# A change to a kernel

A Trainium2 kernel in raw Bass. Each change is traced through the code before it is run; then its result is given, and at the end why.

## The inputs

From the reference program:

~~~python
kernel_name = 'mk_gnn_preln_d4_gnn_r32_1f10a5'
~~~

The reference program's inputs, by name, type and shape:

~~~text
x: float32 [3125, 32]
src: int32 [53125]
dst: int32 [53125]
edge_attr_16: float32 [53125, 16]
edge_type_20: int32 [53125]
L0_gnn_V1: float32 [8, 32, 32]
L0_gnn_a1: float32 [20, 8]
L0_gnn_loop1: float32 [32, 32]
L0_gnn_b1: float32 [32]
L0_gnn_V2: float32 [8, 32, 32]
L0_gnn_a2: float32 [20, 8]
L0_gnn_loop2: float32 [32, 32]
L0_gnn_b2: float32 [32]
L2_gnn_W1f: float32 [80, 64]
L2_gnn_b1f: float32 [64]
L2_gnn_W2f: float32 [64, 32]
L2_gnn_b2f: float32 [32]
L2_gnn_W1b: float32 [80, 64]
L2_gnn_b1b: float32 [64]
L2_gnn_W2b: float32 [64, 32]
L2_gnn_b2b: float32 [32]
L2_gnn_W1n: float32 [64, 64]
L2_gnn_b1n: float32 [64]
L2_gnn_W2n: float32 [64, 32]
L2_gnn_b2n: float32 [32]
L3_gnn_Wq: float32 [32, 32]
L3_gnn_Wk: float32 [32, 32]
L3_gnn_Wv: float32 [32, 32]
L3_gnn_Wo: float32 [32, 32]
~~~

## The kernel

This version passes the check below. Parts that the changes do not touch are left out, as marked.

~~~python
from contextlib import ExitStack
import concourse.bass as bass
from concourse import mybir
ALU = mybir.AluOpType
ACT = mybir.ActivationFunctionType
F32 = mybir.dt.float32
BF16 = mybir.dt.bfloat16
F16 = mybir.dt.float16
I32 = mybir.dt.int32
U32 = mybir.dt.uint32
AX_X = mybir.AxisListType.X
P = 128
N = 3125
# ... lines 14 to 16 left out
F = 32
FE = 16
HID = 64
HEADS, DH = 4, 8
LN_EPS = 1e-5
NB = (N + P - 1) // P
NP_ = NB * P
LAST = N - (NB - 1) * P
EP = P
EC = (E + P - 1) // P
FULL = EC - 1
REST = E - P * FULL
G = 8
BUFS = 5
T = ((E - NB) // P + NB + BUFS * G - 1) // (BUFS * G) * (BUFS * G)
# ... lines 32 to 38 stand in the diff
class Steps:
    def __init__(self, eng, sem, base=0):
        self.eng, self.sem, self.base, self.count = eng, sem, base, 0
    def done(self, instruction):
        instruction.then_inc(self.sem, 1)
        self.count += 1
        self.eng.wait_ge(self.sem, self.base + self.count)
def pipeline(eng, rounds, step, lag):
    for i in range(rounds):
        for k in range(BUFS):
            step(i, k)
    for k in range(lag):
# ... lines 51 to 57 left out
def load_aligned(eng, unused, regs, table, first):
    before = first % 4
    eng.load(unused[0:before] + regs, table[:, first - before:first + len(regs)])
# ... lines 61 to 68 left out
def build(nc, a, out):
    ctx = ExitStack()
    def sb(stack, name, shape, dt=F32):
        return stack.enter_context(nc.sbuf_tensor(name, shape, dt))
    def ps(stack, name, shape, dt=F32):
        return stack.enter_context(nc.psum_tensor(name, shape, dt))
    taken = []
    def sem(stack, name):
        taken.append(stack.enter_context(nc.semaphore(name)))
        return taken[-1]
    def clear_semaphores():
        with nc.Block() as block:
            @block.gpsimd
            def _(pool):
                numbers = sorted(x.num for x in taken)
                first = numbers[0]
                for n, following in zip(numbers, numbers[1:] + [None]):
                    if following != n + 1:
                        pool.sem_clear(range(first, n + 1))
                        first = following
        taken.clear()
    with ctx:
# ... lines 91 to 98 left out
        s = {
            "ident": sb(ctx, "ident", [P, P]),
# ... lines 101 to 111 left out
            "dcol": sb(ctx, "dst_columns", [1, 2, T], I32),
            "last_tile": sb(ctx, "last_tiles", [1, NB], I32),
# ... lines 114 to 118 left out
            "end": sb(ctx, "block_ends", [P, T]),
# ... lines 120 to 124 left out
        with ExitStack() as with_records:
            s["rec"] = sb(with_records, "records", [P, T, REC])
            with ExitStack() as first:
                s["idx_msg"] = sb(first, "message_indices", [P, T], U32)
                s["w_term"] = sb(first, "w_rel_term", [F, R, F])
                second = relation_weights(a, s, sb, sem, first, 2)
# ... lines 131 to 133 left out
            with ExitStack() as st:
                front, parts = flow_front(nc, a, s, sb, sem, st)
                sum_layer(nc, a, s, d, sb, ps, sem, parts)
                flow_layer(nc, a, s, d, sb, ps, sem, front)
        clear_semaphores()
        attention_layer(nc, a, s, d, out, sb, ps, sem)
def nodes_in(sp, tile, dram, signal):
    sp.dma_start(tile[:, 0:(NB - 1) * F].rearrange("p (b f) -> p b f", f=F),
                 dram[0:(NB - 1) * P, :].rearrange("(b p) f -> p b f", p=P)).then_inc(signal, 16)
    sp.dma_start(tile[0:LAST, (NB - 1) * F:NB * F], dram[(NB - 1) * P:N, :]).then_inc(signal, 16)
def sort_edges(nc, a, s, d, sb, ps, sem, second):
    with ExitStack() as st:
        stage = sb(st, "stage", [EP, EC, REC])
        dst = sb(st, "dst_in", [EP, EC], I32)
        src = sb(st, "src_in", [EP, EC], I32)
        typ = s["dstl"][:].bitcast(I32)[:, 0:EC]
        row = sb(st, "sorted_row", [EP, EC], U32)
# ... lines 151 to 153 left out
        with ExitStack() as st2:
# ... lines 155 to 157 left out
            tmp, tmp2 = (s[n][:].bitcast(I32)[:, 0:EC] for n in ("end", "keep"))
# ... lines 159 to 162 left out
            toti = sb(st2, "total_counts_int", [EP, NB], I32)
# ... lines 164 to 183 left out
            with nc.Block() as block:
                @block.sync
                def _(sp):
# ... lines 187 to 203 left out
                    sp.dma_start(d["sorted"][0:T * P, :].rearrange("(p t) w -> p (t w)", p=P),
                                 s["rec"][:].rearrange("p t w -> p (t w)")).then_inc(pads, 16)
# ... lines 206 to 208 left out
                def _(pool):
                    pool.memset(s["ident"][:], 0.0).then_inc(consts, 1)
# ... lines 211 to 222 left out
                    for m in (s["ident"], s["identb"]):
# ... lines 224 to 227 left out
                    pool.memset(s["rec"][:], 0.0).then_inc(recs, 1)
                    pool.wait_ge(recs, 1)
                    pool.memset(s["rec"][:, :, DSTL:DSTL + 1], -1.0).then_inc(recs, 1)
                @block.scalar
                def _(act):
                    act.wait_ge(staged, 96)
                    act.copy(stage[:, :, SRC], src[:]).then_inc(records_staged, 1)
                    act.copy(stage[:, :, TYPE], typ[:]).then_inc(records_staged, 1)
                @block.vector
                def _(dve):
# ... lines 238 to 274 left out
                    dve.tensor_scalar(past, tno, uptoc[:, 0:1], None, ALU.is_ge).then_inc(tmap, 1)
# ... lines 276 to 301 left out
                def _(pe):
# ... lines 303 to 305 left out
                    pe.matmul(pcnt[:, NB:2 * NB], below[0:EP, :], cnt[:], start=False, stop=True,
                              skip_group_check=True).then_inc(counts_ready, 1)
# ... lines 308 to 313 left out
        with ExitStack() as st2:
            sent = s["moved"]["sort"]
            front = table_stage(nc, a, s, d, sb, ps, sem, st2, 1, W, w_ready)
# ... lines 317 to 343 left out
def block_limits(s, sb, ps, sem, st):
    dblk = sb(st, "tile_blocks", [1, T])
    edge = sb(st, "block_edges", [1, 2 * T])
    po = [ps(st, f"p_limits{i}", [P, BANK]) for i in range(2)]
    vs, ready, rep = (sem(st, f"limits_{n}") for n in ("steps", "ready", "replicated"))
# ... lines 349 to 357 left out
        dve.tensor_copy(s["end"][:], po[1][:, 0:T])
        dve.tensor_scalar(s["keep"][:], s["begin"][:], 0.0, None, ALU.is_equal)
        dve.tensor_copy(s["anyt"][:], po[0][:, T:T + NB])
    def pe_part(pe):
        pe.wait_ge(ready, 1)
        pe.matmul(po[0][:, 0:T], s["ones"][0:1, :], edge[:, 0:T], start=True, stop=True)
        pe.matmul(po[0][:, T:T + NB], s["ones"][0:1, :], s["any_tile"][:], start=False, stop=True,
                  skip_group_check=True)
        pe.matmul(po[1][:, 0:T], s["ones"][0:1, :], edge[:, T:2 * T], start=True, stop=True).then_inc(rep, 1)
    return {"dve": dve_part, "pe": pe_part}
PARTS = 4
PT_ = T // PARTS
assert PT_ * PARTS == T and PT_ % 11 == 0
def edge_indices(s, d, sb, sem, st):
    f = sb(st, "index_scratch", [P, T])
    back = [sem(st, f"records_back{c}") for c in range(PARTS)]
    vs, ready = (sem(st, f"index_{n}") for n in ("steps", "ready"))
    def sp_part(sp):
        rows = d["sorted"][0:T * P, :].rearrange("(p t) w -> p t w", p=P)
        for c in range(PARTS):
            sl = slice(c * PT_, (c + 1) * PT_)
            sp.dma_start(s["rec"][:, sl, :].rearrange("p t w -> p (t w)"), rows[:, sl, :].rearrange("p t w -> p (t w)"))\
                .then_inc(back[c], 16)
    def dve_part(dve):
        v = Steps(dve, vs)
        for c in range(PARTS):
            sl = slice(c * PT_, (c + 1) * PT_)
            dve.wait_ge(back[c], 16)
            v.done(dve.tensor_scalar(f[:, sl], s["rec"][:, sl, SRC], float(R), None, ALU.mult))
            dve.tensor_tensor(s["idx_msg"][:, sl], f[:, sl], s["rec"][:, sl, TYPE], ALU.add).then_inc(ready, 1)
# ... lines 388 to 393 left out
def norm_vector(dve, s, v, ln_var, ln_std):
# ... lines 395 to 402 left out
    dve.tensor_scalar(stat[:, 1, :], stat[:, 0, :], 1.0 / F, LN_EPS, ALU.mult, ALU.add).then_inc(ln_var, 1)
    dve.wait_ge(ln_std, 1)
    v.done(dve.reciprocal(stat[:, 3, :], stat[:, 2, :]))
    v.done(dve.scalar_tensor_tensor(out=h3, in0=c3, scalar=0.0, in1=bc(3), op0=ALU.max, op1=ALU.mult))
def norm_scalar(act, s, ln_var, ln_std):
    act.wait_ge(ln_var, 1)
    act.activation(s["stat"][:, 2, :], s["stat"][:, 1, :], ACT.Sqrt).then_inc(ln_std, 1)
def transpose_nodes(pe, s, pt, h_ready, turned, taken):
    pe.wait_ge(h_ready, 1)
    for c in range((NB + 3) // 4):
        if c >= 2:
            pe.wait_ge(taken, c - 1)
# ... lines 415 to 417 left out
        last.then_inc(turned, 1)
def copy_transposed(eng, copy, s, pt, turned, taken):
    for c in range((NB + 3) // 4):
        n = min(4 * P, NP_ - 4 * P * c)
        eng.wait_ge(turned, c + 1)
        copy(s["hT"][0:F, 4 * P * c:4 * P * c + n], pt[c % 2][0:F, 0:n]).then_inc(taken, 1)
TURNS = (NB + 3) // 4
def relation_weights(a, s, sb, sem, st, layer):
    V = sb(st, f"basis{layer}", [F, NBASIS, F])
    coef = sb(st, f"coef{layer}", [F, R * NBASIS])
    W = sb(st, f"w_rel{layer}", [F, R, F])
    Wt = s["w_term"]
    w_in, wstep, w_ready = (sem(st, f"{n}{layer}") for n in ("w_in", "wsteps", "w_ready"))
    def load(sp):
        sp.dma_start(V[:], a[f"L0_gnn_V{layer}"].rearrange("b i o -> i b o")).then_inc(w_in, 16)
        sp.dma_start(coef[:], a[f"L0_gnn_a{layer}"].rearrange("(z r) b -> z (r b)", z=1)
                     .to_broadcast([F, R * NBASIS])).then_inc(w_in, 16)
    def make(eng):
        w = Steps(eng, wstep)
        eng.wait_ge(w_in, 32)
# ... lines 438 to 447 left out
def table_stage(nc, a, s, d, sb, ps, sem, st, layer, W, w_ready):
# ... lines 449 to 451 left out
    py = [[ps(st, f"p_message{layer}{i}{j}", [P, BANK]) for j in range(2)] for i in range(2)]
    x_in, x_zeroed = (sem(st, f"{n}{layer}") for n in ("x_in", "x_zeroed"))
    h_ready, vs, ln_var, ln_std = (sem(st, f"{n}{layer}") for n in ("h_ready", "vsteps", "ln_var", "ln_std"))
    turned, taken, made = (sem(st, f"{n}{layer}") for n in ("turned", "taken", "messages_made"))
# ... lines 456 to 468 left out
    def dve_part(dve, beside=lambda b: None):
# ... lines 470 to 475 left out
        dve.sem_inc(h_ready, 1)
# ... lines 477 to 483 left out
    def act_part(act, beside=lambda b: None):
        if layer == 1:
            norm_scalar(act, s, ln_var, ln_std)
        for b in range(NB):
# ... lines 488 to 490 left out
            act.copy(y[b % 2][:, half:2 * half], py[b % 2][1][:, 0:half]).then_inc(got[1], 1)
            beside(b)
    def pe_part(pe):
        transpose_nodes(pe, s, pt, h_ready, turned, taken)
        pe.wait_ge(taken, TURNS)
# ... lines 496 to 512 left out
CHUNKS = (T + P - 1) // P
FIFTHS = 5
def edge_rows(s, d, sb, sem, st, pt):
    srcf = sb(st, "source_centred", [P, T])
    typf = sb(st, "type_float", [P, T])
    turned = [sb(st, f"{n}_turned", [P, CHUNKS, P], F16) for n in ("src", "type")]
    ready, done, copied, out = (sem(st, f"edge_rows_{n}") for n in ("ready", "done", "copied", "out"))
    def dve_part(dve):
        dve.tensor_scalar(srcf[:], s["rec"][:, :, SRC], float(-MIDDLE), None, ALU.add).then_inc(ready, 1)
        dve.tensor_copy(typf[:], s["rec"][:, :, TYPE]).then_inc(ready, 1)
# ... lines 523 to 536 left out
    def sp_part(sp):
        full = T // P
        for i, n in enumerate(("src_rows", "type_rows")):
            sp.wait_ge(copied, i + 1)
            sp.dma_start(d[n][0:full * P, :].rearrange("(c p) e -> p c e", p=P),
                         turned[i][:, 0:full, :]).then_inc(out, 16)
            sp.dma_start(d[n][full * P:T, :], turned[i][0:T - full * P, full, :]).then_inc(out, 16)
        sp.wait_ge(out, 64)
    return {"dve": dve_part, "pe": pe_part, "sp": sp_part}
def add_up_pass(nc, a, s, d, sb, ps, sem, k, init, finish):
    name = f"rel{k}"
    with ExitStack() as st:
        acc = ps(st, f"{name}_acc", [P, 2 * BANK])
        parts = init(st, acc)
        with ExitStack() as st1:
# ... lines 552 to 579 left out
            with nc.Block() as block:
# ... lines 581 to 692 left out
                def _(act):
                    for g in range(RGROUPS):
# ... lines 695 to 697 left out
                        act.copy(gT[g % 2][:], pp[g % 2][0:3 * F, 0:RW]).then_inc(pick_taken, 1)
# ... lines 699 to 704 left out
                def _(pe):
# ... lines 706 to 710 left out
                    def add(g, t, rhs):
# ... lines 712 to 766 left out
def clear_acc(pe, s, zeros, banks):
    for bank in banks:
        pe.matmul(bank, s["identb"][0:1, :], zeros[0:1, :].bitcast(BF16)[:, 0:BANK], start=True, stop=True,
                  skip_group_check=True)
def relational_layers(nc, a, s, d, sb, ps, sem, second):
# ... lines 772 to 787 left out
    def after_first(st, acc):
        with ExitStack() as st2:
            front = table_stage(nc, a, s, d, sb, ps, sem, st2, 2, W, w_ready)
            with nc.Block() as block:
                @block.vector
                def _(dve):
# ... lines 794 to 796 left out
                    front["dve"](dve)
                block.sync(front["sp"])
                block.scalar(front["act"])
                block.tensor(front["pe"])
# ... lines 801 to 805 left out
def residual_norm(nc, s, d, sb, ps, sem, tag, acc):
    with ExitStack() as st:
        vs, ln_var, ln_std, h_ready, h_out = (sem(st, f"{n}_{tag}") for n in
                                              ("res_steps", "ln_var", "ln_std", "h_ready", "h_out"))
        with nc.Block() as block:
            @block.vector
            def _(dve):
                v = Steps(dve, vs)
                v.done(dve.tensor_tensor(s["x"][:], acc[:, 0:NB * F], s["x"][:], ALU.add))
                norm_vector(dve, s, v, ln_var, ln_std)
                dve.sem_inc(h_ready, 1)
            @block.scalar
            def _(act):
                norm_scalar(act, s, ln_var, ln_std)
            @block.sync
            def _(sp):
                sp.wait_ge(h_ready, 1)
                sp.dma_start(d["nodes"].rearrange("(b p) f -> p b f", p=P),
                             s["h"][:].rearrange("p (b f) -> p b f", f=F)).then_inc(h_out, 16)
                sp.wait_ge(h_out, 16)
def sum_layer(nc, a, s, d, sb, ps, sem, more):
# ... lines 827 to 829 left out
    GT = G - PT
    with ExitStack() as st:
        zeros = sb(st, "sum_zeros", [1, BANK])
# ... lines 833 to 835 left out
        zeroed, vs = (sem(st, f"sum_{n}") for n in ("zeroed", "steps"))
        with ExitStack() as st2:
# ... lines 838 to 842 left out
            turned = [sb(st2, f"sum_picked_turned{b}", [3 * F, PT * P], BF16) for b in range(2)]
# ... lines 844 to 853 left out
            with nc.Block() as block:
# ... lines 855 to 877 left out
                def _(dve):
                    v = Steps(dve, vs)
                    dve.memset(zeros[:], 0.0).then_inc(zeroed, 1)
# ... lines 881 to 886 left out
                    def onehots(out, first, n):
                        return dve.tensor_tensor(out, lanes[:].unsqueeze(1).to_broadcast([P, n, P]),
                                                 s["dstl"][:, first:first + n].unsqueeze(2).to_broadcast([P, n, P]),
                                                 ALU.is_equal)
                    def sources(g, lo, hi):
                        for c in range(lo, hi):
# ... lines 893 to 895 left out
                    for g in range(rounds * bufs):
# ... lines 897 to 900 left out
                        for n in range(FIFTHS):
# ... lines 902 to 904 left out
                            if n < FIFTHS - 2:
                                lo, hi = (x * GT // (FIFTHS - 2) for x in (n, n + 1))
                                onehots(hot[b][:, lo:hi, :], g * G + lo, hi - lo)
# ... lines 908 to 912 left out
                def _(act):
                    for g in range(rounds * bufs):
# ... lines 915 to 917 left out
                        act.copy(turned[g % 2][:], pp[g % 2][0:3 * F, 0:PT * P]).then_inc(pick_taken, 1)
# ... lines 919 to 921 left out
                        act.copy(picked[g % 2][:], pt[:, 0:PT * 3 * F]).then_inc(turn_taken, 1)
                @block.tensor
                def _(pe):
                    pe.wait_ge(zeroed, 2)
                    clear_acc(pe, s, zeros, [acc[:, 0:BANK], acc[:, BANK:2 * BANK]])
                    regs = [[pe.alloc_register(f"sum_col{i}{t}") for t in range(G)] for i in range(3)]
                    unused = [pe.alloc_register(f"sum_unused{i}") for i in range(3)]
                    def add(g, t, hot, rhs):
                        col = pe.snap(regs[g % 3][t], min_val=0, max_val=(NB - 1) * F)
                        for x in rhs:
                            last = pe.matmul(acc[:, bass.ds(col, F)], hot, x, start=False, stop=True,
                                             skip_group_check=True)
# ... lines 934 to 943 left out
                    def gathered_rows(g):
# ... lines 945 to 947 left out
                        for t in range(GT):
                            last = add(g, t, hot[b][:, t, :], [rows[b][:, t, :]])
                        last.then_inc(rows_used, 1)
                    def turn(g):
                        pe.wait_ge(pick_taken, g + 1)
                        if g >= 1:
                            pe.wait_ge(turn_taken, g)
                        for t in range(PT):
                            last = pe.transpose(pt[:, t * 3 * F:(t + 1) * 3 * F], turned[g % 2][:, t * P:(t + 1) * P],
                                                s["identb"][0:3 * F, 0:3 * F])
                        last.then_inc(turn_done, 1)
                    def picked_rows(g):
                        pe.wait_ge(hot_ready, g + 1)
                        pe.wait_ge(turn_taken, g + 1)
                        for t in range(PT):
                            last = add(g, GT + t, hotb[g % bufs][:, t, :],
# ... lines 964 to 967 left out
                    for g in range(groups):
                        if g + 1 < groups:
                            pick(g + 1)
                        turn(g)
                        if g >= 1:
                            picked_rows(g - 1)
                        if g == groups - 1:
                            picked_rows(g)
                        gathered_rows(g)
            residual_norm(nc, s, d, sb, ps, sem, "b", acc)
def to_row(ap):
    return ap.rearrange("(z f) -> z f", z=1)
XW = 2 * F + FE + 1
def flow_front(nc, a, s, sb, sem, st):
    f = {
# ... lines 983 to 1000 stand in the diff
        w1f, w1b = a["L2_gnn_W1f"], a["L2_gnn_W1b"]
        for rows, frm, bwd in ((0, F, 0), (F, 0, F)):
            sp.dma_start(W1[rows:rows + F, 0:HID], w1f[frm:frm + F, :]).then_inc(w_in, 16)
            sp.dma_start(W1[rows:rows + F, HID:2 * HID], w1b[bwd:bwd + F, :]).then_inc(w_in, 16)
        sp.dma_start(W1[2 * F:2 * F + FE, 0:HID], w1f[2 * F:2 * F + FE, :]).then_inc(w_in, 16)
        sp.dma_start(W1[2 * F:2 * F + FE, HID:2 * HID], w1b[2 * F:2 * F + FE, :]).then_inc(w_in, 16)
        sp.dma_start(W1[XW - 1:XW, 0:HID], to_row(a["L2_gnn_b1f"])).then_inc(w_in, 16)
# ... lines 1008 to 1037 stand in the diff
                  allow_small_or_imprecise_dtypes=True).then_inc(const, 1)
    return f, {"sp": sp_part, "dve": dve_part, "pool": pool_part}
def flow_layer(nc, a, s, d, sb, ps, sem, front):
    G = 4
# ... lines 1042 to 1049 stand in the diff
        with ExitStack() as st2:
            hot = [sb(st2, f"flow_onehot{b}", [P, G, P], BF16) for b in range(BUFS)]
            X = [sb(st2, f"flow_x{b}", [P, G, XW]) for b in range(BUFS)]
            OT = sb(st2, "flow_onehot_turned", [P, G, P], BF16)
            hs = sb(st2, "flow_h_stack", [P, NB, 3, F], BF16)
            XT = sb(st2, "flow_x_turned", [XW, G * P])
            H = sb(st2, "flow_hidden", [2 * HID, G * P])
            M = [sb(st2, f"flow_messages{b}", [P, 3, G, 2 * F]) for b in range(BUFS)]
            S = [sb(st2, f"flow_by_q{b}", [P, G, 3, 4 * F], BF16) for b in range(BUFS)]
            J = [sb(st2, f"flow_onehot_j{b}", [P, G, QJ], BF16) for b in range(BUFS)]
            pOT = ps(st2, "p_onehot_turned", [P, 2 * BANK], BF16)
            pXT = ps(st2, "p_x_turned", [P, BANK])
            pH = ps(st2, "p_hidden", [P, BANK])
            pQ = ps(st2, "p_dst_rows", [P, BANK])
            (h_parts, vs, hot_ready, used, ot_done, ot_copied, q_done, q_copied, ea_copied, xt_done,
             xt_copied, h_done, hid_ready, m_done, ms, msg_ready, m_taken) = (
                sem(st2, f"flow_{n}") for n in
                ("h_parts", "steps", "hot_ready", "used", "ot_done", "ot_copied", "q_done",
                 "q_copied", "ea_copied", "xt_done", "xt_copied", "h_done", "hid_ready", "m_done", "mstep",
                 "msg_ready", "m_taken"))
            gathered = s["moved"]["flow"]
            with nc.Block() as block:
# ... lines 1072 to 1082 left out
                def _(dve):
                    v = Steps(dve, vs)
# ... lines 1085 to 1096 left out
                    def source_onehot(g, b, t):
                        dve.tensor_scalar(J[b][:, t, :], iotaj[:], srcj[:, bass.ds(g * G + t, 1)], None, ALU.is_equal)
                    def destinations(i, g, b):
                        dve.wait_ge(xt_done, g + 1)
                        dve.wait_ge(q_done, g + 1)
                        dve.tensor_reduce(X[b][:, :, F:2 * F], pQ[:, 0:3 * G * F]
                                          .rearrange("p (t k f) -> p t f k", k=3, f=F), AX_X, ALU.add)\
                            .then_inc(q_copied, 1)
                    def messages(i, g, b):
                        dve.wait_ge(m_done, g + 1)
                        dve.tensor_tensor(M[b][:, 0], pH[:, 0:2 * G * F].rearrange("p (t f) -> p t f", f=2 * F),
                                          b2[:].unsqueeze(1).to_broadcast([P, G, 2 * F]), ALU.add).then_inc(m_taken, 1)
# ... lines 1109 to 1120 left out
                        for k in range(3):
                            if k == 2:
                                dve.wait_ge(ms, g * MS + MS)
                            last = dve.tensor_tensor(
                                S[b][:, :, k, :].rearrange("p t (q f) -> p t q f", q=4),
                                top(M[b][:, k])[:, :, F:2 * F].unsqueeze(2).to_broadcast([P, G, 4, F]),
                                qm[:, bass.ds(g * G, G), :].unsqueeze(3).to_broadcast([P, G, 4, F]), ALU.mult)
# ... lines 1128 to 1135 left out
                def _(act):
                    def edges(i, g, b):
                        act.wait_ge(xt_done, g + 1)
                        act.copy(X[b][:, :, 2 * F:XW], s["rec"][:, bass.ds(g * G, G), 0:FE + 1]).then_inc(ea_copied, 1)
                    def onehots(i, g, b):
                        act.wait_ge(ot_done, g + 1)
                        act.copy(OT[:].rearrange("p t e -> p (t e)"), pOT[:, 0:G * P]).then_inc(ot_copied, 1)
                    def hidden(i, g, b):
                        act.wait_ge(h_done, g + 1)
                        act.activation(H[:], pH[:], ACT.Relu).then_inc(hid_ready, 1)
                    def inputs(i, g, b):
                        act.wait_ge(xt_done, g + 1 + BUFS)
                        act.copy(XT[:], pXT[0:XW, :]).then_inc(xt_copied, 1)
                    def step(i, k):
                        stage(onehots, i, k, 0)
                        stage(hidden, i, k, 1)
# ... lines 1152 to 1155 left out
                def _(pe):
# ... lines 1157 to 1172 left out
                    def turn_inputs(i, g, b):
# ... lines 1174 to 1176 left out
                        for t in range(G):
                            last = pe.transpose(pXT[0:XW, t * P:(t + 1) * P], X[b][:, t, :], s["ident"][:])
                        last.then_inc(xt_done, 1)
                    def first_products(i, g, b):
                        pe.wait_ge(xt_copied, g + 1)
                        pe.wait_ge(m_taken, g + 1)
                        pe.matmul(pH[:], W1[:], XT[:], start=True, stop=True).then_inc(h_done, 1)
                    def second_products(i, g, b):
                        pe.wait_ge(hid_ready, g + 1)
                        for t in range(G):
                            last = pe.matmul(pH[:, 2 * t * F:2 * (t + 1) * F], H[:, t * P:(t + 1) * P], W2[:],
                                             start=True, stop=True)
                        last.then_inc(m_done, 1)
                    def add_up(i, g, b, products):
                        if products[0] == 0:
                            pe.wait_ge(msg_ready, g + 1)
                        for n in products:
                            t, k = divmod(n, 3)
                            pe.matmul(accF[:, bass.ds(cols[b, t], F)], hot[b][:, t, :], top(M[b][:])[:, k, t, 0:F],
                                      start=False, stop=True, skip_group_check=True)
                            for lo, hi in ((0, BANK), (BANK, QJ)):
                                last = pe.matmul(accB[:, lo:hi], S[b][:, t, k, :],
                                                 J[b][:, t, lo:hi], start=False, stop=True, skip_group_check=True)
# ... lines 1200 to 1202 left out
                    pe.sem_inc(used, BUFS)
                    pe.sem_inc(xt_done, BUFS)
                    pe.sem_inc(m_taken, 1)
                    clear_acc(pe, s, zeros, [x[:, i * BANK:(i + 1) * BANK] for x in (accF, accB) for i in range(2)])
                    def step(i, k):
                        stage(turn_onehots, i, k, 0)
                        stage(first_products, i, k, 1)
                        stage(add_up, i, k, 3, (0, 1, 2))
                        stage(second_products, i, k, 1)
                        stage(pick_destinations, i, k, 0)
                        stage(add_up, i, k, 3, (3, 4, 5, 6, 7, 8, 9))
                        stage(turn_inputs, i, k, 0)
# ... lines 1215 to 1252 stand in the diff
                        act.activation(HT[0:HID, 4 * P * c:4 * P * c + n], po[0:HID, (c % 2) * BANK:(c % 2) * BANK + n],
                                       ACT.Relu, bias=bn1[:, 0:1]).then_inc(h_ready, 1)
                    norm_scalar(act, s, ln_var, ln_std)
                @block.gpsimd
                def _(pool):
# ... lines 1258 to 1287 stand in the diff
                        last = pe.matmul(po[:, b * F:(b + 1) * F], HT[:, b * P:(b + 1) * P], Wn2[:],
                                         start=True, stop=True)
                    last.then_inc(o_done, 1)
def attention_layer(nc, a, s, d, out, sb, ps, sem):
    with ExitStack() as st:
        q = sb(st, "att_q_parts", [P, 3, NB * F])
        Wo = sb(st, "att_wo", [F, F])
        tmax = sb(st, "tile_max", [P, T, HEADS])
        O = sb(st, "tile_sums", [P, T, OW])
        pick = sb(st, "att_pick", [3 * G * HEADS, G, P], BF16)
        only = sb(st, "att_head_rows", [3 * G * HEADS, HEADS])
        negb = sb(st, "att_mask_bias", [P, 1])
        w_in = sem(st, "att_weights_in")
        with ExitStack() as st2:
# ... lines 1302 to 1307 left out
            turned, taken, q_done, q_taken, kv_out, kv_taken, h_ready, pre = (
                sem(st2, f"att_{n}") for n in
                ("turned", "taken", "qkv_done", "q_taken", "kv_out", "kv_taken", "h_ready", "prepared"))
            with nc.Block() as block:
# ... lines 1312 to 1326 left out
                def _(sp):
                    for i, n in enumerate(("Wq", "Wk", "Wv")):
                        sp.dma_start(Wp[:, i * F:(i + 1) * F], a[f"L3_gnn_{n}"]).then_inc(w_in, 16)
                    sp.dma_start(Wo[:], a["L3_gnn_Wo"]).then_inc(w_in, 16)
                    sp.wait_ge(kv_taken, TURNS)
# ... lines 1332 to 1335 left out
                def _(dve):
                    dve.sem_inc(h_ready, 1)
                    copy_transposed(dve, dve.tensor_copy, s, pt, turned, taken)
                    for c in range(TURNS):
# ... lines 1340 to 1344 left out
                        dve.tensor_scalar(q[:, 0, 4 * F * c:4 * F * c + F * n].rearrange("p (b f) -> p b f", b=n),
                                          pp[c % 2][:, 0:3 * F * n].rearrange("p (b f) -> p b f", b=n)[:, :, 0:F],
                                          float(DH) ** -0.5, None, ALU.mult).then_inc(q_taken, 1)
                    dve.wait_ge(q_taken, TURNS)
# ... lines 1349 to 1351 left out
                    dve.tensor_reduce(only[:], heads[:], AX_X, ALU.add)
                @block.tensor
                def _(pe):
                    transpose_nodes(pe, s, pt, h_ready, turned, taken)
                    pe.wait_ge(taken, TURNS)
                    pe.wait_ge(w_in, 64)
                    for c in range(TURNS):
# ... lines 1359 to 1365 left out
        with ExitStack() as st2:
# ... lines 1367 to 1384 left out
            (indexed, hot_ready, go, ot_done, ot_copied, q_done, vs, parts_ready, parts_turned, parts_copied,
             score_done, max_ready, rows_done, gap_ready, e_ready, msg_ready, o_done, o_copied, max_kept, go_pe,
             tparts_ready, mparts_ready, ts, mst, row_ready) = (
                sem(st2, f"attp_{n}") for n in
                ("indexed", "hot_ready", "waits", "ot_done", "ot_copied", "q_done", "steps", "parts_ready",
                 "parts_turned", "parts_copied", "score_done", "max_ready", "rows_done", "gap_ready", "e_ready",
                 "msg_ready", "o_done", "o_copied", "max_kept", "tensor_waits",
# ... lines 1392 to 1394 left out
            with nc.Block() as block:
# ... lines 1396 to 1407 left out
                def _(dve):
# ... lines 1409 to 1411 left out
                    def onehots(i, g, b):
                        dve.wait_ge(o_done, g + 1)
# ... lines 1414 to 1417 left out
                    def scores(i, g, b):
                        v = Steps(dve, vs, g * VS)
                        dve.wait_ge(gathered[b], i * (16 * G) + 16 * G)
                        dve.wait_ge(q_done, g + 1)
                        v.done(dve.tensor_tensor(prod[:], pQ[:, 0:G * F].rearrange("p (t f) -> p t f", f=F),
                                                 KV[b][:, :, 0:F], ALU.mult))
                        v.done(dve.tensor_reduce(sc[b][:, 0].rearrange("p t h -> p (t h)"),
                                                 prod[:].rearrange("p t (h e) -> p (t h) e", e=DH), AX_X, ALU.add))
# ... lines 1426 to 1437 left out
                    def gaps(i, g, b):
                        dve.wait_ge(rows_done, g + 1)
                        dve.tensor_reduce(rowmax[:], pO[:, 0:3 * G * HEADS]
                                          .rearrange("p (t k h) -> p t h k", k=3, h=HEADS), AX_X, ALU.add)\
# ... lines 1442 to 1444 left out
                    def messages(i, g, b):
                        dve.wait_ge(e_ready, g + 1)
                        v = Steps(dve, mst, g * 2)
                        v.done(dve.tensor_tensor(msg[b][:, 0, :, 0:F].rearrange("p t (h e) -> p t h e", e=DH),
                                                 KV[b][:, :, F:2 * F].rearrange("p t (h e) -> p t h e", e=DH),
                                                 msg[b][:, 0, :, F:OW].unsqueeze(3).to_broadcast([P, G, HEADS, DH]),
                                                 ALU.mult))
# ... lines 1452 to 1463 left out
                def _(act):
                    def masks(i, g, b):
                        act.wait_ge(ot_done, g + 1)
                        flat = lambda x: x[:].rearrange("p t e -> p (t e)")
                        act.copy(flat(OT[b]), pOT[:]).then_inc(ot_copied, 1)
# ... lines 1469 to 1479 left out
                    def keep_maxima(i, g, b):
                        act.wait_ge(max_ready, g * G + G + PR)
                        act.copy(tmax[:, bass.ds(g * G, G), :], tm[b][:, 0]).then_inc(max_kept, 1)
                    def keep_sums(i, g, b):
                        act.wait_ge(o_done, g + 1 + BUFS)
# ... lines 1485 to 1495 left out
                def _(pe):
# ... lines 1497 to 1535 left out
                    def add_up(i, g, b):
# ... lines 1537 to 1541 left out
                        last.then_inc(o_done, 1)
                    pe.sem_inc(o_done, BUFS)
# ... lines 1544 to 1559 left out
        with ExitStack() as st2:
            begin, end, keep, anyt = (s[n] for n in ("begin", "end", "keep", "anyt"))
# ... lines 1562 to 1569 left out
            po = ps(st2, "p_att_out", [P, 2 * BANK])
            vs, gap, wexp, att_ready, turned, taken, o_done, x_ready, x_out = (
                sem(st2, f"join_{n}") for n in ("steps", "gap_ready", "exp_ready",
# ... lines 1573 to 1575 left out
            with nc.Block() as block:
                @block.vector
                def _(dve):
# ... lines 1579 to 1610 left out
                    for c in range(TURNS):
                        n = min(4, NB - 4 * c) * P
                        dve.wait_ge(turned, c + 1)
                        dve.tensor_copy(aT[:, 4 * P * c:4 * P * c + n], pt[c % 2][0:F, 0:n]).then_inc(taken, 1)
                    dve.wait_ge(o_done, 1)
                    dve.tensor_tensor(s["x"][:], po[:, 0:NB * F], s["x"][:], ALU.add).then_inc(x_ready, 1)
# ... lines 1617 to 1621 left out
                def _(pe):
                    def outputs(c):
                        pe.wait_ge(taken, c + 1)
# ... lines 1625 to 1629 left out
                    for c in range(TURNS):
                        if c >= 2:
                            pe.wait_ge(taken, c - 1)
# ... lines 1633 to 1635 left out
                        last.then_inc(turned, 1)
                        if c >= 1:
                            outputs(c - 1)
                    outputs(TURNS - 1).then_inc(o_done, 1)
                @block.sync
                def _(sp):
                    sp.wait_ge(x_ready, 1)
                    sp.dma_start(out[0:(NB - 1) * P, :].rearrange("(b p) f -> p b f", p=P),
                                 s["x"][:, 0:(NB - 1) * F].rearrange("p (b f) -> p b f", f=F)).then_inc(x_out, 16)
                    sp.dma_start(out[(NB - 1) * P:N, :], s["x"][0:LAST, (NB - 1) * F:NB * F]).then_inc(x_out, 16)
# ... lines 1646 to 1658 left out
        array = np.ascontiguousarray(inputs[name])
# ... lines 1660 to 1664 left out
~~~

## The check

Each version is built for the chip and then run in the instruction-level simulator with its race detector on. The run must end, and the outputs must be finite and agree with the reference within bounds. A version can fail by a data race, a semaphore race, a deadlock, NaN or inf, wrong values, a read of memory that it has not written, or a refusal by the build. The simulator fills memory that was never written with NaN and refuses most reads of bytes that still belong to an earlier tile. The race detector takes semaphore waits and drains, with what follows from them, as order. Queue order serves between TensorE's matmuls and transposes, except in the row-tile case below; on another engine it does not order a compute instruction's write after an earlier compute instruction's read, whatever the distance. It also counts as data races, when nothing orders them, two engines on one PSUM bank and 32-partition quadrant, reads included; two matmuls from different row tiles of one tiling mode into one bank and quadrant; and two Pool instructions in which different Q7 cores both read or both write the same 16 partitions, the cores being counted from each operand's start partition. A wait on an engine's compute instruction covers its earlier compute instructions. Most reads of SBUF or PSUM bytes last written under another tensor's name are refused, padding included.

## Change 1, to the kernel above

~~~diff
--- before.py
+++ after.py
@@ -32,7 +32,7 @@
 ROUNDS = T // G // BUFS
 ONE, DSTL, SRC, TYPE, REC = FE, FE + 1, FE + 2, FE + 3, FE + 4
 SB = 4
-QJ = (NB // 4) * P + LAST
+QJ = (N + 3) // 4
 NEG = -1.0e30
 OW = F + HEADS
 BANK = 512
@@ -983,18 +983,17 @@
         "W1": sb(st, "flow_w1", [XW, 2 * HID]),
         "W2": sb(st, "flow_w2", [2 * HID, 2 * F]),
         "b2": sb(st, "flow_b2", [P, 2 * F]),
-        "Wn1": sb(st, "node_w1", [2 * F, HID]),
+        "Wn1": sb(st, "node_w1", [F, HID]),
+        "Wn1b": sb(st, "node_w1_backward", [P, HID]),
         "bn1": sb(st, "node_b1", [HID, 1]),
         "Wn2": sb(st, "node_w2", [HID + 1, F]),
-        "total": sb(st, "flow_total", [P, NB, 2 * F]),
+        "total": sb(st, "flow_total", [P, NB, F]),
         "zeros": sb(st, "flow_zeros", [1, BANK]),
         "iotaj": sb(st, "iota_j", [P, QJ], F16),
         "srcj": sb(st, "source_j", [P, T]),
         "qm": sb(st, "source_q_mask", [P, T, 4], BF16),
     }
-    si = sb(st, "source_int", [P, T], I32)
-    si2 = sb(st, "source_int2", [P, T], I32)
-    sf = sb(st, "source_q", [P, T])
+    sf = [sb(st, f"source_q{i}", [P, T]) for i in range(3)]
     w_in, w_zero, steps, const = (sem(st, f"flow_{n}") for n in ("weights_in", "w2_zeroed", "front_steps", "iota_made"))
     def sp_part(sp):
         W1, W2, b2 = f["W1"], f["W2"], f["b2"]
@@ -1008,30 +1007,30 @@
         sp.dma_start(W1[XW - 1:XW, HID:2 * HID], to_row(a["L2_gnn_b1b"])).then_inc(w_in, 16)
         sp.dma_start(b2[:, 0:F], to_row(a["L2_gnn_b2f"]).to_broadcast([P, F])).then_inc(w_in, 16)
         sp.dma_start(b2[:, F:2 * F], to_row(a["L2_gnn_b2b"]).to_broadcast([P, F])).then_inc(w_in, 16)
-        sp.dma_start(f["Wn1"][:], a["L2_gnn_W1n"]).then_inc(w_in, 16)
+        sp.dma_start(f["Wn1"][:], a["L2_gnn_W1n"][0:F, :]).then_inc(w_in, 16)
+        for q in range(4):
+            sp.dma_start(f["Wn1b"][q * F:(q + 1) * F, :], a["L2_gnn_W1n"][F:2 * F, :]).then_inc(w_in, 16)
         sp.dma_start(f["bn1"][:], a["L2_gnn_b1n"].rearrange("(p z) -> p z", z=1)).then_inc(w_in, 16)
         sp.dma_start(f["Wn2"][0:HID, :], a["L2_gnn_W2n"]).then_inc(w_in, 16)
         sp.dma_start(f["Wn2"][HID:HID + 1, :], to_row(a["L2_gnn_b2n"])).then_inc(w_in, 16)
         sp.wait_ge(w_zero, 1)
         sp.dma_start(W2[0:HID, 0:F], a["L2_gnn_W2f"]).then_inc(w_in, 16)
         sp.dma_start(W2[HID:2 * HID, F:2 * F], a["L2_gnn_W2b"]).then_inc(w_in, 16)
-        sp.wait_ge(w_in, 16 * 16)
+        sp.wait_ge(w_in, 16 * 20)
     def dve_part(dve):
         v = Steps(dve, steps)
         dve.memset(f["W2"][:], 0.0).then_inc(w_zero, 1)
         v.done(dve.memset(f["zeros"][:], 0.0))
         v.done(dve.memset(f["total"][:], 0.0))
-        v.done(dve.tensor_copy(si[:], s["rec"][:, :, SRC]))
-        v.done(dve.tensor_scalar(si2[:], si[:], 9, 7, ALU.arith_shift_right, ALU.logical_shift_left))
-        v.done(dve.tensor_copy(sf[:], si2[:]))
-        v.done(dve.tensor_scalar(si2[:], si[:], P - 1, None, ALU.bitwise_and))
-        v.done(dve.tensor_copy(f["srcj"][:], si2[:]))
-        v.done(dve.tensor_tensor(f["srcj"][:], f["srcj"][:], sf[:], ALU.add))
-        v.done(dve.tensor_scalar(si2[:], si[:], 7, None, ALU.arith_shift_right))
-        v.done(dve.tensor_scalar(si2[:], si2[:], 3, None, ALU.bitwise_and))
-        v.done(dve.tensor_copy(sf[:], si2[:]))
+        source = s["rec"][:, :, SRC]
+        v.done(dve.tensor_scalar(sf[0][:], source, float(QJ), None, ALU.is_ge))
+        for i in (1, 2):
+            v.done(dve.scalar_tensor_tensor(out=sf[i][:], in0=source, scalar=float((i + 1) * QJ), in1=sf[i - 1][:],
+                                            op0=ALU.is_ge, op1=ALU.add))
+        dve.scalar_tensor_tensor(out=f["srcj"][:], in0=sf[2][:], scalar=float(-QJ), in1=source,
+                                 op0=ALU.mult, op1=ALU.add)
         for q in range(4):
-            dve.scalar_tensor_tensor(out=f["qm"][:, :, q], in0=sf[:], scalar=float(q), in1=s["rec"][:, :, ONE],
+            dve.scalar_tensor_tensor(out=f["qm"][:, :, q], in0=sf[2][:], scalar=float(q), in1=s["rec"][:, :, ONE],
                                      op0=ALU.is_equal, op1=ALU.mult)
     def pool_part(pool):
         pool.iota(f["iotaj"][:], pattern=[[1, QJ]], base=0, channel_multiplier=0,
@@ -1042,8 +1041,8 @@
     rounds = T // G // BUFS
     stage = stages(rounds)
     with ExitStack() as st:
-        W1, W2, b2, Wn1, bn1, Wn2, total, zeros, iotaj, srcj, qm = (
-            front[n] for n in ("W1", "W2", "b2", "Wn1", "bn1", "Wn2", "total", "zeros", "iotaj", "srcj", "qm"))
+        W1, W2, b2, Wn1, Wn1b, bn1, Wn2, total, zeros, iotaj, srcj, qm = (
+            front[n] for n in ("W1", "W2", "b2", "Wn1", "Wn1b", "bn1", "Wn2", "total", "zeros", "iotaj", "srcj", "qm"))
         back = sb(st, "backward_sums", [P, QJ])
         accF = ps(st, "flow_acc_fwd", [P, 2 * BANK])
         accB = ps(st, "flow_acc_bwd", [P, 2 * BANK])
@@ -1215,38 +1214,32 @@
                         stage(add_up, i, k, 3, (10, 11))
                     pipeline(pe, rounds, step, 3)
         with ExitStack() as st2:
-            FT = [sb(st2, f"flow_total_turned{i}", [2 * F, 4 * P]) for i in range(2)]
+            FT = [sb(st2, f"flow_total_turned{i}", [F, 4 * P]) for i in range(2)]
             HT = sb(st2, "node_hidden", [HID + 1, TURNS * 4 * P])
             px = [ps(st2, f"p_node{i}", [P, BANK]) for i in range(2)]
             po = ps(st2, "p_node_out", [P, 2 * BANK])
-            vs, b_ready, b_turned, b_taken, t_turned, t_taken, h_done, h_ready, o_done, ln_var, ln_std, x_ready, h_out = (
-                sem(st2, f"node_{n}") for n in ("steps", "back_ready", "back_turned", "back_taken", "turned", "taken",
+            vs, b_ready, f_ready, t_turned, t_taken, h_done, h_ready, o_done, ln_var, ln_std, x_ready, h_out = (
+                sem(st2, f"node_{n}") for n in ("steps", "back_ready", "forward_ready", "turned", "taken",
                                                 "hidden_done", "hidden_ready", "out_done", "ln_var", "ln_std",
                                                 "x_ready", "h_out"))
             with nc.Block() as block:
                 @block.vector
                 def _(dve):
                     v = Steps(dve, vs)
-                    dve.tensor_copy(back[:], accB[:, 0:QJ]).then_inc(b_ready, 1)
-                    v.done(dve.tensor_copy(total[:, :, 0:F], accF[:, 0:NB * F].rearrange("p (b f) -> p b f", f=F)))
-                    for c in range(TURNS):
-                        n = P if c < TURNS - 1 else LAST
-                        q = min(4, NB - 4 * c)
-                        dve.wait_ge(b_turned, c + 1)
-                        dve.tensor_copy(total[0:n, 4 * c:4 * c + q, F:2 * F],
-                                        px[c % 2][0:n, 0:q * F].rearrange("p (b f) -> p b f", f=F)).then_inc(b_taken, 1)
+                    dve.tensor_copy(total[:], accF[:, 0:NB * F].rearrange("p (b f) -> p b f", f=F)).then_inc(f_ready, 1)
                     for c in range(TURNS):
                         n = min(4, NB - 4 * c) * P
                         dve.wait_ge(t_turned, c + 1)
                         if c >= 2:
                             dve.wait_ge(h_done, c - 1)
-                        dve.tensor_copy(FT[c % 2][:, 0:n], px[c % 2][0:2 * F, 0:n]).then_inc(t_taken, 1)
+                        dve.tensor_copy(FT[c % 2][:, 0:n], px[c % 2][0:F, 0:n]).then_inc(t_taken, 1)
                     dve.wait_ge(o_done, 1)
                     v.done(dve.scalar_tensor_tensor(out=s["x"][:], in0=po[:, 0:NB * F], scalar=0.0, in1=s["x"][:],
                                                     op0=ALU.max, op1=ALU.add))
                     norm_vector(dve, s, v, ln_var, ln_std)
                 @block.scalar
                 def _(act):
+                    act.copy(back[:], accB[:, 0:QJ]).then_inc(b_ready, 1)
                     for c in range(TURNS):
                         n = min(4, NB - 4 * c) * P
                         act.wait_ge(h_done, c + 1)
@@ -1258,30 +1251,37 @@
                     pool.memset(HT[HID:HID + 1, :], 1.0).then_inc(x_ready, 1)
                 @block.tensor
                 def _(pe):
-                    pe.wait_ge(b_ready, 1)
-                    for c in range(TURNS):
-                        n = P if c < TURNS - 1 else LAST
-                        if c >= 2:
-                            pe.wait_ge(b_taken, c - 1)
-                        pe.transpose(px[c % 2][0:n, 0:P], back[:, c * P:c * P + n], s["ident"][:]).then_inc(b_turned, 1)
-                    pe.wait_ge(b_taken, TURNS)
+                    pe.wait_ge(f_ready, 1)
                     def turn(c):
                         if c >= 2:
                             pe.wait_ge(t_taken, c - 1)
                         for b in range(4 * c, min(4 * c + 4, NB)):
-                            last = pe.transpose(px[c % 2][0:2 * F, (b % 4) * P:(b % 4 + 1) * P], total[:, b, :],
+                            last = pe.transpose(px[c % 2][0:F, (b % 4) * P:(b % 4 + 1) * P], total[:, b, :],
                                                 s["ident"][:])
                         last.then_inc(t_turned, 1)
-                    turn(0)
-                    for c in range(TURNS):
-                        if c + 1 < TURNS:
-                            turn(c + 1)
+                    def hidden(c):
+                        lo = 4 * P * c
                         n = min(4, NB - 4 * c) * P
+                        bank = po[0:HID, (c % 2) * BANK:(c % 2) * BANK + n]
                         pe.wait_ge(t_taken, c + 1)
                         if c >= 2:
                             pe.wait_ge(h_ready, c - 1)
-                        pe.matmul(po[0:HID, (c % 2) * BANK:(c % 2) * BANK + n], Wn1[:], FT[c % 2][:, 0:n],
-                                  start=True, stop=True).then_inc(h_done, 1)
+                        last = pe.matmul(bank, Wn1[:], FT[c % 2][:, 0:n], start=True, stop=True)
+                        for q in range(4):
+                            first, end = max(lo, q * QJ), min(lo + n, (q + 1) * QJ)
+                            if first < end:
+                                last = pe.matmul(bank[:, first - lo:end - lo], Wn1b[q * F:(q + 1) * F, :],
+                                                 back[q * F:(q + 1) * F, first - q * QJ:end - q * QJ],
+                                                 start=False, stop=True, skip_group_check=True,
+                                                 tile_position=(q * F, 0))
+                        last.then_inc(h_done, 1)
+                    turn(0)
+                    turn(1)
+                    pe.wait_ge(b_ready, 1)
+                    for c in range(TURNS):
+                        hidden(c)
+                        if c + 2 < TURNS:
+                            turn(c + 2)
                     pe.wait_ge(h_ready, TURNS)
                     pe.wait_ge(x_ready, 1)
                     for b in range(NB):
~~~

### Trace

1. The diff, hunk by hunk.
- `QJ`: 6·128+53 = 821 becomes (3125+3)//4 = 782. Touches `iotaj`, `J`, `back`, `accB` columns.
- `flow_front` buffers: `Wn1` shrinks to [32,64], new `Wn1b` [128,64], `total` becomes [P,25,32], `si`/`si2` go, `sf` becomes three tiles.
- `sp_part`/`dve_part`: four more DMAs on `w_in`, wait 16·20; q and j computed in float; the `srcj` write has no `v.done`.
- `flow_layer`: unpacks `Wn1b`.
- Node block, DVE/ACT: `FT` [32,512]; `b_turned`/`b_taken` go, `f_ready` is new; the `back` copy moves to ScalarE.
- Node block, PE: back transposes go; `hidden(c)` adds K=32 matmuls with `tile_position=(q * F, 0)` into `po`.

2. Constants. NB = 25, LAST = 53, TURNS = 7, NP_ = 3200. 4·782 = 3128 ≥ 3125, so each node is q·782 + j with q ≤ 3. The `add_up` slices `(0, BANK), (BANK, QJ)` are 512 and 270 columns, inside the two banks of `accB`. `iotaj` holds 0..781 in F16, exact.

3. Does `w_in` reach its target? W1: 4 + 2 + 2 = 8; b2: 2; Wn1: 1; Wn1b: 4; bn1: 1; Wn2: 2; W2: 2. Total 20, equal to `sp.wait_ge(w_in, 16 * 20)`; without the four new ones 16, the old constant. All 128 partitions of `Wn1b` are written under that name. The count closes.

4. Front on DVE. `sf[0]` = src≥782, `sf[1]` = (src≥1564)+`sf[0]`, `sf[2]` = (src≥2346)+`sf[1]`, each under `v.done`. For src 800: q = 1, j = 18; for 3124: q = 3, j = 778; for a zero pad: q = 0, masked by `rec[:, :, ONE]`. The `srcj` write and the four `qm` writes only read `sf[2]` and `rec` and write distinct bytes. `srcj` is first read in `source_onehot`, in a later block; the lines between are left out. Both SBUF inputs start at partition 0.

5. Moved `back` copy. `act.copy(back[:], accB[:, 0:QJ]).then_inc(b_ready, 1)` reads the banks of `accB` while DVE reads those of `accF`, a separate tensor. ScalarE may read PSUM and writes fp32 to SBUF. PE reads `back` only after `pe.wait_ge(b_ready, 1)`. The next ACT instruction touches `po` and `HT`. No pair is open here.

6. Removed transposes and their waits. `pe.wait_ge(b_taken, TURNS)` used to cover `total`; `pe.wait_ge(f_ready, 1)` now does. `turn(c+2)` rewrites `px[c % 2]` after `t_taken ≥ c+1`, the copy of chunk c. `FT[c % 2]` is rewritten after `h_done ≥ c-1`, and `h_done` rides on the last matmul of `hidden(c-2)`. The `po` bank is reused after `h_ready ≥ c-1`. Progress: `turn(0)`, `turn(1)` give `t_turned` = 2; DVE copies 0 and 1; `hidden(0)` gives `h_done` = 1, `turn(2)` follows, DVE copy 2 needs `t_turned ≥ 3`, `h_done ≥ 1`, both met. At c = 6 DVE needs `t_turned ≥ 7` (issued after `hidden(4)`) and `h_done ≥ 5`. No cycle.

7. Matmuls of `hidden(c)`, by hand. Every output is `po[0:64]`, quadrants 0 and 1, bank c % 2.
- c=0, nodes 0–512: `Wn1` (partitions 0–31, row tile 0), then q=0, row tile 0.
- c=1, 512–1024: `Wn1`; q=0 columns 0–270; q=1 columns 270–512, row tile 32.
- c=2, 1024–1536: `Wn1`; q=1 over all 512 columns.
- c=3, 1536–2048: q=1 columns 0–28; q=2 columns 28–512.
- c=4, 2048–2560: q=2 columns 0–298; q=3 columns 298–512.
- c=5: q=3 only.
- c=6, n = 128: q=3, nodes 3072–3128, `back[96:128, 726:782]`, in bounds; columns 56–128 keep the `Wn1` product.

8. Are these operands and values right? Both `Wn1b[q*F:(q+1)*F]` and `back[q*F:(q+1)*F]` start at partition 32q, the output at partition 0, so `(q * F, 0)` matches the placement that the Trainium skill, "TensorE: Matmul & The Clock Gate", requires. The `start=True` matmul clears the bank's bits and sets them on columns 0..n, so the `start=False` matmuls add. `S[b][:, t, k, :]` is laid out `(q f)`, so `accB` row q·32+f, column j holds node q·782+j, as `hidden` reads it. The arithmetic is consistent if the writes are ordered.

9. Are the writes into one bank ordered? Before the change `Wn1` had 64 rows and was the only matmul per bank. Now `Wn1[:]` and `FT` have 32 rows, so that matmul has the same shape, K = 32 and M = 64, as the `Wn1b` ones, sitting at row tile 0. In `hidden(1)` the lines issue, with no wait or drain between them,
`pe.matmul(bank, Wn1[:], FT[c % 2][:, 0:n], start=True, stop=True)`, then q=0 at `(0, 0)`, then q=1 at `(32, 0)`, all into bank 1 of `po`, partitions 0–63. Only the last carries `then_inc(h_done, 1)`, and PE never waits on `h_done`. The Trainium skill, "PSUM — Partial Sum Buffer", states that different row tiles cannot use one bank at the same time, that software must synchronise them, and that two such writes into one bank and quadrant raise the collision error; it also states, for other pairs of engines, that disjoint columns of the bank still collide. The check gives queue order to TensorE except across row tiles. The q=0 and q=1 matmuls both carry an explicit position in the same mode, so the finding does not hang on how `Wn1`'s matmul is tiled. This is an unordered pair on every schedule.

10. Other pairs across chunks. `hidden(0)` uses row tile 0 alone. `hidden(2)` writes bank 0 after `h_ready ≥ 1`, which follows `h_done ≥ 1`, ordering it after `hidden(0)`. Inside `hidden(2)` to `hidden(6)` the conflict of step 9 repeats. The final `Wn2` matmuls follow `pe.wait_ge(h_ready, TURNS)`.

11. Space. `Wn1b` adds 256 bytes a partition, three `sf` tiles replace three of equal size, `total` and the `QJ` tiles shrink; PSUM tensors are unchanged. No refusal for space follows.

12. Weighing. Counts, waits, bounds and values close in steps 2–8. The fault certain to be met is the row-tile conflict of step 9, first in `hidden(1)` on bank 1 of `po`, between row tile 0 and row tile 32. A refusal of the tile position at build is possible but not shown by the printed lines. The forecast is a data race, a PSUM bank conflict between matmuls of different row tiles.

Verdict before the run: it fails with a data race (chance of passing: 6 in 100).

### Result

The version failed with a data race.

~~~text
PsumBankConflict: PSUM bank conflict (core 0): PE WRITE(p_node_out) and the earlier PE WRITE(p_node_out) both use PSUM bank 7, partitions 0-31, and nothing orders them: the earlier instruction is PE instruction #11827 and engine PE is only synchronized with PE instructions through #11819. PSUM collision: two Tensor Engine matmuls from different row tiles (stationary operands at SBUF partitions 0 and 32, tiling mode 32x64) write the same PSUM bank quadrant (partitions 0-63 and 0-63) without ordering. The PE array runs different row tiles of one tiling mode concurrently; on trn2 this is NRT error 1004 (PSUM_COLLISION) at 4 or more fp32 columns per matmul and silently wrong sums at 1-2 columns.
Prior Instruction I-44115 :  PE Matmult out=[dt.float32@p_node_out_set+512:[[1024, 64], [1, 270]]] in=[dt.float32@backward_sums_set+512:[[782, 32], [1, 270]], dt.float32@node_w1_backward_set:[[64, 32], [1, 64]]] start_tensor_calc=False stop_tensor_calc=True tile_size=(32, 64) tile_position=(0, 0) 
Current Instruction I-44116 :  PE Matmult out=[dt.float32@p_node_out_set+782:[[1024, 64], [1, 242]]] in=[dt.float32@backward_sums_set+25024:[[782, 32], [1, 242]], dt.float32@node_w1_backward_set+2048:[[64, 32], [1, 64]]] start_tensor_calc=False stop_tensor_calc=True tile_size=(32, 64) tile_position=(32, 0)  update:S[node_hidden_done]++1
~~~

## Trying a fix

Step 9 found this: #11827 (I-44116), q=1 at (32, 0), follows I-44115, q=0 at (0, 0), in bank 7, within `hidden(1)`. The explicit `tile_position` hunk set it off. Each earlier matmul must complete before the next row tile writes; semaphore steps in `hidden` supply that for all chunks.

~~~diff
--- before.py
+++ after.py
@@ -1219,6 +1219,6 @@
             px = [ps(st2, f"p_node{i}", [P, BANK]) for i in range(2)]
             po = ps(st2, "p_node_out", [P, 2 * BANK])
-            vs, b_ready, f_ready, t_turned, t_taken, h_done, h_ready, o_done, ln_var, ln_std, x_ready, h_out = (
-                sem(st2, f"node_{n}") for n in ("steps", "back_ready", "forward_ready", "turned", "taken",
+            vs, row_steps, b_ready, f_ready, t_turned, t_taken, h_done, h_ready, o_done, ln_var, ln_std, x_ready, h_out = (
+                sem(st2, f"node_{n}") for n in ("steps", "row_steps", "back_ready", "forward_ready", "turned", "taken",
                                                 "hidden_done", "hidden_ready", "out_done", "ln_var", "ln_std",
                                                 "x_ready", "h_out"))
@@ -1253,4 +1253,5 @@
                 def _(pe):
                     pe.wait_ge(f_ready, 1)
+                    w = Steps(pe, row_steps)
                     def turn(c):
                         if c >= 2:
@@ -1271,4 +1272,5 @@
                             first, end = max(lo, q * QJ), min(lo + n, (q + 1) * QJ)
                             if first < end:
+                                w.done(last)
                                 last = pe.matmul(bank[:, first - lo:end - lo], Wn1b[q * F:(q + 1) * F, :],
                                                  back[q * F:(q + 1) * F, first - q * QJ:end - q * QJ],
~~~

`w.done(last)` makes the tensor engine wait for the previous matmul before each `Wn1b` product, so `Wn1`, q=0 and q=1 are ordered. The last product still carries only `h_done`. The new count has one incrementer and one waiter, both the tensor engine, and each wait is for a matmul already issued, so no deadlock or semaphore race follows, and thirteen semaphores match the count before the change. The remaining risk is a later fault, such as wrong values in the q/j split, that the conflict hid; steps 4 and 8 make it small. Chance of passing: 88 in 100.

The patched version passed the check.

The run confirms that ordering the products in `hidden` cures the fault; the patched version was not run on a chip. Between `Wn1` and q=0 in `hidden(0)` and `hidden(1)`, the wait is more than needed, since both use row tile 0. The split over row tiles stays; their overlap within a chunk goes. "#11827 (I-44116)" is wrong: the message gives #11827 to the earlier instruction, I-44115.

## Why change 1 failed

The rule that decides the case stands in the message and in the Trainium skill, "PSUM — Partial Sum Buffer": different row tiles of one tiling mode may not write one bank and quadrant unordered, and queue order does not serve. The original kernel issued one 64-row matmul per chunk, so it had no such pair. A chip would meet the fault too: both sources give error 1004 from 4 fp32 columns per matmul, which both products exceed.

The trace in hindsight. Steps 7 and 9 decided it. The result settles step 12's doubt: the build accepted `tile_position`. Step 4 rested on left-out lines for the first read of `srcj`; the patched version keeps that write unchanged and passes. Step 10's repeat in `hidden(2)`, `hidden(5)` and `hidden(6)` assumes that `Wn1`'s matmul shares the 32x64 mode: likely, but no run tested it alone. In `hidden(3)` and `hidden(4)` both positions are explicit, also not tested alone. The patched version orders the products in all of these chunks. The trace named no second fault, and the patched version's run showed none.

To carry over. When a change adds matmuls whose operands start at different row tiles, list the PSUM bank and quadrants each one writes. Two row tiles of one tiling mode into one bank and quadrant need a semaphore wait or drain between them, even on disjoint columns.
